# A change to a kernel

A Trainium2 kernel in raw Bass. Each change is traced through the code before it is run; then its result is given, and at the end why.

## The inputs

From the reference program:

~~~python
kernel_name = 'mk_recurrent_d1_jaxref_r4_f74a61'
~~~

The reference program's inputs, by name, type and shape:

~~~text
L0_attn_x: float32 [16, 512, 256]
L0_attn_W_down: float32 [256, 128]
L0_attn_b_down: float32 [128]
L0_attn_W_in: float32 [128, 512]
L0_attn_conv_w: float32 [256, 4]
L0_attn_conv_b: float32 [256]
L0_attn_W_x: float32 [256, 64]
L0_attn_W_dt: float32 [32, 256]
L0_attn_b_dt: float32 [256]
L0_attn_A_log: float32 [256, 16]
L0_attn_D_skip: float32 [256]
L0_attn_W_out: float32 [256, 128]
L0_attn_ln_g: float32 [128]
L0_attn_ln_b: float32 [128]
L0_attn_W_up: float32 [128, 256]
L0_attn_b_up: float32 [256]
L0_ffn_gate: float32 [256, 8]
L0_ffn_W1: float32 [8, 256, 512]
L0_ffn_b1: float32 [8, 512]
L0_ffn_W2: float32 [8, 512, 256]
L0_ffn_b2: float32 [8, 256]
~~~

## The kernel

This version passes the check below. Parts that the changes do not touch are left out, as marked.

~~~python
from contextlib import ExitStack
import concourse.bass as bass
from concourse import mybir
ALU = mybir.AluOpType
ACT = mybir.ActivationFunctionType
AX = mybir.AxisListType
F32 = mybir.dt.float32
BF16 = mybir.dt.bfloat16
I32 = mybir.dt.int32
U32 = mybir.dt.uint32
P = 128
NSEQ, L, D = 16, 512, 256
TT = L // P
KD = D // P
BD = 128
DIN = 256
NH = DIN // P
NST = 16
TAPS = 4
DTR = 32
E, HID = 8, 512
KH = HID // P
TOP_K = 2
EPS = 1e-5
PAIRS = NST // 2
TOKENS = NSEQ * L
UNIT = 8
NU = TOKENS // (UNIT * P)
RING = 4
ROW = D + 2
SLOTS = 512
ST = SLOTS // P
REGION = TOKENS + SLOTS
NO_TOKEN = float(1 << 20)
TILES = 3 * (NSEQ - 2)
assert TILES >= TOP_K * TOKENS // SLOTS + E
NT = TILES + 1
FRONT = ["V0", "V1", "Z0", "Z1", "X", "D0", "D1"]
FRONT_AT = {4: ["V0"], 5: ["V1"], 6: ["Z0", "Z1"], 9: ["X"], 11: ["D0", "D1"]}
BACK = ["M", "MT", "S0", "S1"]
BACK_AT = {5: ["M"], 7: ["MT"], 8: ["S0", "S1"]}
TILE_JOBS = ["h0", "h1", "h2", "h3", "T0", "T1", "o0", "o1"]
def tile_jobs(q, n):
    m = q * NST + n
    return [(x // 8, TILE_JOBS[x % 8]) for x in range(3 * m // 2, 3 * (m + 1) // 2)]
def build(nc, x, W_down, b_down, W_in, conv_w, conv_b, W_x, W_dt, b_dt, A_log, D_skip, W_out, ln_g, ln_b,
          W_up, b_up, gate, W1, b1, W2, b2, out, slots_dram, f_dram, s_dram):
    with ExitStack() as ctx:
        def sb(name, shape, dt=F32):
            return ctx.enter_context(nc.sbuf_tensor(name, shape, dt))
        def ps(name):
            return ctx.enter_context(nc.psum_tensor(name, [P, 512], F32))
        def sem(name):
            return ctx.enter_context(nc.semaphore(name))
# ... lines 55 to 77 left out
        before = sb("before", [P, P])
        ones = sb("ones", [P, P])
# ... lines 80 to 90 left out
        def part(*shape):
            nonlocal taken
            size = 1
            for k in shape:
                size *= k
            flat = shared[:, taken:taken + size]
            taken += size
            names = "abcd"[:len(shape)]
            if len(shape) == 1:
                return flat
            return flat.rearrange(f"p ({' '.join(names)}) -> p {' '.join(names)}",
                                  **{k: v for k, v in list(zip(names, shape))[1:]})
# ... lines 103 to 131 left out
        picked = sb("picked", [P, UNIT, E])
        weight = sb("weight", [P, UNIT, E])
        slot = sb("slot", [P, UNIT, E])
        is_hi = sb("is_hi", [P, UNIT, E])
        w_hi = sb("w_hi", [P, UNIT, E])
        w_lo = sb("w_lo", [P, UNIT, E])
        e_hi = sb("e_hi", [P, UNIT, E])
        small = sb("small", [P, 8, UNIT])
        slot_lo = sb("slot_lo", [P, RING, UNIT], U32)
        slot_hi = sb("slot_hi", [P, RING, UNIT], U32)
        next_slot = sb("next_slot", [P, E])
        iotas_i = sb("iotas_i", [P, 3 * E + 16 + NT], I32)
        iotas = sb("iotas", [P, 3 * E + 16 + NT])
        list_start = iotas[:, 0:E]
        token2 = iotas[:, E:2 * E]
        expert_no = iotas[:, 2 * E:3 * E]
        tile_marks = iotas[:, 3 * E:3 * E + 16]
        tile_no = iotas[:, 3 * E + 16:]
        counts = sb("counts", [P, E])
        tiles_in = sb("tiles_in", [P, E])
        tiles_end = sb("tiles_end", [P, E])
        over_mark = sb("over_mark", [P, E, 16])
        past = sb("past", [P, NT, E])
        tile_first = sb("tile_first", [P, NT])
        tile_row = sb("tile_row", [P, NT])
        xz = sb("xz", [P, 2, 2 * NH, L])
        xdbl = sb("xdbl", [64, L])
        bc = sb("bc", [96, 2, L], BF16)
        bc_rest = sb("bc_rest", [32, L])
        bc_mid = sb("bc_mid", [32, L], BF16)
        dt_v = sb("dt_v", [P, NH, L])
        dt_m = sb("dt_m", [P, NH, L])
        dt = sb("dt", [P, 2, NH, L])
        u_sb = sb("u_sb", [P, 2, NH, L])
        decay = sb("decay", [P, 2, NH, L])
        drive = sb("drive", [P, NH, L])
        state = sb("state", [P, 4, NH, L])
# ... lines 169 to 187 left out
        pM = ps("pM")
# ... lines 189 to 198 left out
        iotas_float = sem("iotas_float")
# ... lines 200 to 214 left out
        r_h_read = sem("r_h_read")
        r_step = sem("r_step")
        r_step2 = sem("r_step2")
        r_exp = sem("r_exp")
        r_mask = sem("r_mask")
        r_place = sem("r_place")
        r_place_read = sem("r_place_read")
# ... lines 222 to 291 left out
        def front_count(f, job):
            return f * len(FRONT) + FRONT.index(job) + 1
        def back_count(b, job):
            return b * len(BACK) + BACK.index(job) + 1
        def tile_pos(i, job):
            return 2 + i * len(TILE_JOBS) + TILE_JOBS.index(job) + 1
        def tile_of(k, q, t):
            return 6 * k + 3 * q + t, (q + t) % 2, 3 * k + (3 * q + t) // 2
        def later(s, n, back=4):
            return n >= back or not isinstance(s, int) or s > 0
# ... lines 302 to 306 left out
        def column(v, n):
            return v.rearrange("(c p) -> p c", p=P) if n > 1 else v.rearrange("(p c) -> p c", c=1)
# ... lines 309 to 331 left out
        def _(sp):
            def load_unit(u):
                if u >= RING:
                    sp.wait_ge(r_scattered[u % RING], 16 * 2 * UNIT * (u // RING))
                sp.dma_start(rows[u % RING][:, :, 0:D], x_units[u]).then_inc(x_loaded[u % RING], 16)
            def load_tile(i, buf):
                row = sp.value_load(tile_table[0:1, 0, bass.ds(i, 1)], min_val=0, max_val=E * REGION)
                e = sp.value_load(tile_table[0:1, 1, bass.ds(i, 1)], min_val=0, max_val=E - 1)
                sp.dma_start(slot_rows[buf], slots_dram[bass.ds(row, SLOTS), :].rearrange(
                    "(c p) w -> p c w", p=P)).then_inc(tile_loaded[buf], 16)
                sp.dma_start(w1[buf], W1[bass.ds(e, 1)].rearrange("o (k p) h -> p (o k) h", p=P)).then_inc(
                    tile_loaded[buf], 16)
                sp.dma_start(w2[buf], W2[bass.ds(e, 1)].rearrange("o (k p) d -> p (o k) d", p=P)).then_inc(
                    tile_loaded[buf], 16)
                sp.dma_start(b2_wide[buf], b2[bass.ds(e, 1)].rearrange("o d -> (o d)").partition_broadcast(P)).then_inc(
                    tile_loaded[buf], 16)
            def next_tile(i, buf):
                sp.wait_ge(y_ready, i - 1)
                load_tile(i, buf)
            def store_s(b):
                sp.wait_ge(s_ready, b + 1)
                sp.dma_start(s_seqs[b], s_out[:, :, :]).then_inc(s_stored, 16)
            def load_mix(d, buf):
                sp.dma_start(f_rows[buf], f_seqs[d]).then_inc(m_loaded[buf], 16)
                sp.dma_start(s_rows[buf], s_seqs[d]).then_inc(m_loaded[buf], 16)
                sp.dma_start(x_rows[buf], x_seqs[d]).then_inc(m_loaded[buf], 16)
            def store_mix(d, buf):
                sp.wait_ge(m_out, d + 1)
                sp.dma_start(out_seqs[d], o_rows[buf]).then_inc(m_stored[buf], 16)
# ... lines 361 to 378 left out
            for j in range(RING):
                sp.wait_ge(r_scattered[j], 16 * 2 * UNIT * (NU // RING))
            load_tile(0, 0)
            load_tile(1, 1)
# ... lines 383 to 411 left out
        def _(pe):
            mm = nc.tensor.matmul
            turn_banks = [pB[0], pB[1], pC, pY[0]]
            def turn_unit(u, j):
                pe.wait_ge(r_xn, u + 1)
                for k in range(KD):
                    for half in range(2):
                        bank = turn_banks[2 * k + half]
                        for c in range(4):
                            last = nc.tensor.transpose(bank[:, c * P:(c + 1) * P],
                                                       rows[j][:, 4 * half + c, k * P:(k + 1) * P], ident[:, :])
                        last.then_inc(r_turned, 1)
            def project_unit(u, j):
                pe.wait_ge(r_turn_read, 4 * u + 4)
                for c in range(UNIT):
                    for k in range(KD):
                        last = mm(pY[1][:, c * E:(c + 1) * E], xnT[j % 2][:, k, c * P:(c + 1) * P], w_gate[:, k, :],
                                  start=(k == 0), stop=(k == KD - 1))
                last.then_inc(r_logits, 1)
                for half in range(2):
                    for k in range(KD):
                        last = mm(pF[half][:, :], w_down[:, k, :], xnT[j % 2][:, k, half * L:(half + 1) * L],
                                  start=(k == 0), stop=(k == KD - 1))
                    last.then_inc(r_h, 1)
            def place_unit(u, j):
                pe.wait_ge(r_mask, u + 1)
                pe.wait_ge(r_h_read, 2 * u + 2)
                picks = mask[:, j % 2, :, :]
                mm(pM[:, 0:UNIT * E], before[:, :], picks.rearrange("p c e -> p (c e)"), start=True, stop=False,
                   skip_group_check=True)
                for c in range(UNIT):
                    if c < UNIT - 1:
                        mm(pM[:, (c + 1) * E:UNIT * E], ones[:, :],
                           picks[:, c, :].unsqueeze(1).broadcast_to([P, UNIT - 1 - c, E]),
                           start=False, stop=False, skip_group_check=True)
                    last = mm(pM[:, UNIT * E:(UNIT + 1) * E], ones[:, :], picks[:, c, :],
                              start=False, stop=(c == UNIT - 1), skip_group_check=True)
                last.then_inc(r_place, 1)
            def spread(s, q, n):
                g = s * NST + n
                if n == 0:
                    pe.wait_ge(split_step, 4 * (s + 1))
                    pe.wait_ge(bc_shifted, 2 * (s + 1))
                if later(s, n, 2):
                    pe.wait_ge(drive_ready, g - 1)
                mm(pB[n % 2][:, :], select[:, n, :], bc[:, q, :], start=True, stop=True).then_inc(b_wide_ready, 1)
                if later(s, n, 1):
                    pe.wait_ge(c_copied, g)
                mm(pC[:, :], select[:, NST + n, :], bc[:, q, :], start=True, stop=True).then_inc(c_wide_ready, 1)
            def add_up(s, pair):
                pe.wait_ge(paired, s * PAIRS + pair + 1)
                if pair == 0 and later(s, 0):
                    pe.wait_ge(y_read, s)
                for half in range(NH):
                    last = mm(pY[half][:, :], ident[:, :], state[:, 2 * pair % 4, half, :],
                              start=(pair == 0), stop=(pair == PAIRS - 1), skip_group_check=True)
                last.then_inc(summed, 1)
            def add_up_at(s, n, first=False):
                if n % 2 == 0 and (n >= 4 or not first):
                    add_up(s if n >= 4 else s - 1, (n - 4) // 2 % PAIRS)
            def front_job(f, q, job, back_done):
                if job != FRONT[0] or later(f, 0):
                    pe.wait_ge(front_drained, front_count(f, job) - 1)
                if back_done is not None:
                    pe.wait_ge(back_drained, back_done)
                i = int(job[1]) if len(job) > 1 else 0
                if job[0] == "V":
                    for t in range(TAPS):
                        last = mm(pM[:, :], w_conv[:, t, i * P:(i + 1) * P], h_all[:, f, t:t + L],
                                  start=(t == 0), stop=(t == TAPS - 1))
                elif job[0] == "Z":
                    last = mm(pM[:, :], w_in[:, DIN + i * P:DIN + (i + 1) * P], h_all[:, f, TAPS - 1:],
                              start=True, stop=True)
                elif job == "X":
                    pe.wait_ge(silu_done, f + 1)
                    for k in range(NH):
                        last = mm(pM[0:64, :], w_x[:, k, :], xz[:, q, k, :], start=(k == 0), stop=(k == NH - 1))
                else:
                    last = mm(pM[:, :], w_dt[32:64, i * P:(i + 1) * P], xdbl[32:64, :], start=True, stop=True)
                last.then_inc(front_filled, 1)
# ... lines 492 to 511 left out
            def turn_slots(buf):
                for k in range(KD):
                    for c in range(ST):
                        yield k, pF[k][:, c * P:(c + 1) * P], slot_rows[buf][:, c, k * P:(k + 1) * P]
            def expert_job(k, q, t, job):
# ... lines 517 to 535 left out
                else:
                    for c in range(2):
                        row_tile = 2 * part_no + c
                        for kk in range(KH):
                            last = mm(bank[:, c * D:(c + 1) * D], hT[buf][:, kk, row_tile * P:(row_tile + 1) * P],
                                      w2[buf][:, kk, :], start=(kk == 0), stop=(kk == KH - 1))
                last.then_inc(ffn_filled, 1)
            def sequence(s, q, k=None, first=False, last=False):
                f_done, b_done = (s + 1) * len(FRONT), None
                for n in range(NST):
                    spread(s, q, n)
                    add_up_at(s, n, first)
                    for job in [] if last else FRONT_AT.get(n, []):
                        front_job(s + 1, 1 - q, job, b_done)
                        f_done = front_count(s + 1, job)
                    for job in [] if first else BACK_AT.get(n, []):
                        back_job(s - 1, job, f_done)
                        b_done = back_count(s - 1, job)
                    if k is not None:
                        for t, job in tile_jobs(1 - q, n):
                            expert_job(k, 1 - q, t % 3, job)
            pe.wait_ge(dve_consts, 4)
            pe.wait_ge(taps_diag, TAPS * NH)
            for t in range(TAPS):
                for half in range(NH):
                    at = (t % 2) * DIN + half * P
                    last = mm(pF[t // 2][:, at:at + P], ones[:, :], tap_diag[:, t, half, :], start=True, stop=True)
                last.then_inc(taps_wide, 1)
            pe.wait_ge(lnb_wide, 1)
            pe.wait_ge(w_ready, n_small)
            mm(pM[:, 0:D], ln_b_wide[:, :], w_up[:, :], start=True, stop=True).then_inc(lnb_up, 1)
            pe.wait_ge(w_made, TAPS + 2)
            pe.wait_ge(consts_ready, n_consts)
            turn_unit(0, 0)
            project_unit(0, 0)
            def route_lap(lap, last=False):
                for j in range(RING):
                    u = lap * RING + j
                    if last and j == RING - 1:
                        place_unit(u, j)
                    else:
                        turn_unit(u + 1, (j + 1) % RING)
                        place_unit(u, j)
                        project_unit(u + 1, (j + 1) % RING)
            with pe.Fori(0, NU // RING - 1) as lap:
                route_lap(lap)
            route_lap(NU // RING - 1, last=True)
            pe.wait_ge(r_place_read, 2 * NU)
            pe.wait_ge(r_h_read, 2 * NU)
            for job in FRONT:
                front_job(0, 0, job, None)
            sequence(0, 0, first=True)
            pe.wait_ge(tile_loaded[0], 64)
            for k, dst, src in turn_slots(0):
                ins = nc.tensor.transpose(dst, src, ident[:, :])
                if dst is not None and k == 0:
                    last0 = ins
            last0.then_inc(ffn_filled, 1)
            ins.then_inc(ffn_filled, 1)
            with pe.Fori(0, NSEQ // 2 - 1) as k:
                sequence(2 * k + 1, 1, k)
                sequence(2 * k + 2, 0, k)
            sequence(NSEQ - 1, 1, last=True)
            add_up(NSEQ - 1, PAIRS - 2)
            add_up(NSEQ - 1, PAIRS - 1)
            for job in BACK:
                back_job(NSEQ - 1, job, NSEQ * len(FRONT))
        @block.scalar
        def _(act):
            act_fn, copy = nc.scalar.activation, nc.scalar.copy
            def rstd(count, step, stats, mv, log, dst):
                act.wait_ge(stats, 2 * count)
                act_fn(log, mv[:, :, 1], ACT.Ln, bias=eps_c[:, :]).then_inc(step, 1)
                act.wait_ge(step, 2 * count - 1)
                act_fn(dst, log, ACT.Exp, scale=-0.5).then_inc(step, 1)
            def unit_rstd(u):
                rstd(u + 1, r_rstd, r_stats, ln_mv, ln_log[:, :], ln_rstd[:, :])
            def drain_unit(u, j):
                for k in range(KD):
                    for half in range(2):
                        act.wait_ge(r_turned, 4 * u + 2 * k + half + 1)
                        copy(xnT[j % 2][:, k, half * L:(half + 1) * L], [pB[0], pB[1], pC, pY[0]][2 * k + half][:, :]
                             ).then_inc(r_turn_read, 1)
                for half in range(2):
                    act.wait_ge(r_h, 2 * u + half + 1)
                    act.sem_inc(act_passed, 1)
                    act_fn(h_all[:, 2 * u + half, TAPS - 1:], pF[half][:, :], ACT.Identity,
                           bias=b_down_c[:, :]).then_inc(r_h_read, 1)
            def unit_exp(u):
                act.wait_ge(r_step, 12 * u + 3)
                act_fn(lexp[:, :, :], lexp[:, :, :], ACT.Exp).then_inc(r_exp, 1)
            def c_copy(s, n):
                g = s * NST + n
                act.wait_ge(c_wide_ready, g + 1)
                if later(s, n, 2):
                    act.wait_ge(seen_ready, g - 1)
                copy(c_wide[:, n % 2, :], pC[:, :]).then_inc(c_copied, 1)
            def decays(s, q, n):
                g = s * NST + n
                if n == 0:
                    act.wait_ge(dt_ready, s + 1)
                if later(s, n, 2):
                    act.wait_ge(scanned, g - 1)
                for half in range(NH):
                    last = act_fn(decay[:, n % 2, half, 1:], dt[:, q, half, 1:], ACT.Exp,
                                  scale=a_neg[:, half, n:n + 1])
                last.then_inc(decay_ready, 1)
            def drain_slots(i, job, buf):
                part_no = int(job[1])
                act.wait_ge(ffn_filled, tile_pos(i - 1, job) if not isinstance(i, int) or i > 0 else part_no + 1)
                copy(slotT[buf][:, part_no, :], pF[part_no][:, :]).then_inc(ffn_free[part_no], 1)
            def expert_drain(k, q, t, job):
                i, buf, done = tile_of(k, q, t)
                part_no = int(job[1])
                if job[0] == "h":
                    at = TILE_JOBS.index(job)
                    act.wait_ge(ffn_filled, tile_pos(i, job))
                    if job == "h0":
                        act.wait_ge(b1_tile_ready, i + 1)
                    act_fn(hT[buf][:, part_no, :], pF[at % 2][:, :], ACT.Relu,
                           bias=b1_tile[:, buf, part_no:part_no + 1]).then_inc(ffn_free[at % 2], 1)
                elif job[0] == "T":
                    drain_slots(i + 1, job, 1 - buf)
# ... lines 659 to 672 left out
            def silu_front(f, q):
                act.wait_ge(front_drained, front_count(f, "Z1"))
                act_fn(xz[:, q, :, :], xz[:, q, :, :], ACT.Silu).then_inc(silu_done, 1)
            def shift_parts(f, q):
                act.wait_ge(split_step, 4 * (f + 1))
                copy(bc[32:64, q, :], bc_mid[:, :]).then_inc(bc_shifted, 1)
                copy(bc[64:96, q, :], bc_rest[:, :]).then_inc(bc_shifted, 1)
            def dt_exps(f, q):
                act.wait_ge(negabs_ready, f + 1)
                act_fn(u_sb[:, q, :, :], dt_m[:, :, :], ACT.Exp).then_inc(dt_exp, 1)
                act.wait_ge(dt_exp, f + 1)
                act_fn(dt[:, q, :, :], u_sb[:, q, :, :], ACT.Ln, bias=1.0).then_inc(dt_ln, 1)
            def back_copy(b, job):
                act.wait_ge(back_filled, back_count(b, job))
                src = pM[:, :].rearrange("p (c m) -> p c m", c=TT) if job == "M" else pM[:, :]
                copy(m_sb if job == "M" else mnT, src).then_inc(back_drained, 1)
            def front_step(f, q, n):
                for job in FRONT_AT.get(n, []):
                    front_drain(f, q, job)
                if n == 7:
                    silu_front(f, q)
                if n == 11:
                    shift_parts(f, q)
                if n == 12:
                    dt_exps(f, q)
            def back_step(b, n):
                if n == 5:
                    back_copy(b, "M")
                if n == 6:
                    rstd(b + 1, m_rstd_step, m_stats_step, m_mv, m_log[:, :], m_rstd[:, :])
                if n == 7:
                    back_copy(b, "MT")
            def sequence(s, q, k=None, first=False, last=False):
                for n in range(NST):
                    c_copy(s, n)
                    decays(s, q, n)
                    if not last:
                        front_step(s + 1, 1 - q, n)
                    if not first:
                        back_step(s - 1, n)
                    if k is not None:
                        for t, job in tile_jobs(1 - q, n):
                            expert_drain(k, 1 - q, t % 3, job)
            act.wait_ge(w_ready, n_small)
            act_fn(a_exp[:, :, :], a_log_c[:, :, :], ACT.Exp).then_inc(a_exp_ready, 1)
            act.wait_ge(a_exp_ready, 1)
            nc.scalar.mul(a_neg[:, :, :], a_exp[:, :, :], -1.0).then_inc(a_ready, 1)
            act.wait_ge(a_ready, 1)
            act.wait_ge(dve_consts, 4)
            unit_rstd(0)
            drain_unit(0, 0)
            def route_lap(lap, last=False):
                for j in range(RING):
                    u = lap * RING + j
                    if last and j == RING - 1:
                        unit_exp(u)
                    else:
                        unit_rstd(u + 1)
                        unit_exp(u)
                        drain_unit(u + 1, (j + 1) % RING)
            with act.Fori(0, NU // RING - 1) as lap:
                route_lap(lap)
            route_lap(NU // RING - 1, last=True)
            for n in range(NST):
                front_step(0, 0, n)
            sequence(0, 0, first=True)
            for job in ("T0", "T1"):
                drain_slots(0, job, 0)
            with act.Fori(0, NSEQ // 2 - 1) as k:
                sequence(2 * k + 1, 1, k)
                sequence(2 * k + 2, 0, k)
            sequence(NSEQ - 1, 1, last=True)
            for n in range(NST):
                back_step(NSEQ - 1, n)
            def silu_mix(d, buf):
                act.wait_ge(m_added, d + 1)
                act_fn(f_rows[buf][:, :, 0:D], f_rows[buf][:, :, 0:D], ACT.Silu).then_inc(m_silu, 1)
            with act.Fori(0, NSEQ // 2) as k:
                for buf in range(2):
                    silu_mix(2 * k + buf, buf)
        @block.vector
        def _(dve):
            tt, ts, stt = nc.vector.tensor_tensor, nc.vector.tensor_scalar, nc.vector.scalar_tensor_tensor
            reduce, vcopy = nc.vector.tensor_reduce, nc.vector.tensor_copy
            def statistics(count, step, n, src, stats, mv):
                for c in range(n):
                    last = nc.vector.bn_stats(stats[:, c, :], src(c))
                last.then_inc(step, 1)
                dve.wait_ge(step, 2 * count - 1)
                dve.sem_inc(dve_passed, 1)
                for c in range(n):
                    last = nc.vector.bn_aggr(mv[:, c, :], stats[:, c, :])
                last.then_inc(step, 1)
                dve.wait_ge(step, 2 * count)
            def normalise_unit(u, j, laps):
                dve.wait_ge(x_loaded[j], 16 * (laps + 1))
                statistics(u + 1, r_stats, UNIT, lambda c: rows[j][:, c, 0:D], ln_stats, ln_mv)
                dve.wait_ge(r_rstd, 2 * (u + 1))
                for c in range(UNIT):
                    last = ts(rows[j][:, c, 0:D], rows[j][:, c, 0:D], ln_mv[:, c, 0:1], ln_rstd[:, c:c + 1],
                              ALU.subtract, ALU.mult)
                last.then_inc(r_xn, 1)
            def wide(v):
                return v.unsqueeze(2).broadcast_to([P, UNIT, E])
            def route_unit(u, j):
                lmax, lsum, linv, psum_k, guarded, pinv, hi, both = (small[:, i, :] for i in range(8))
                count = 12 * u
                def step(ins):
                    nonlocal count
                    ins.then_inc(r_step, 1)
                    count = count + 1
                    dve.wait_ge(r_step, count)
                dve.wait_ge(r_logits, u + 1)
                step(vcopy(logits[:, :, :], pY[1][:, 0:UNIT * E].rearrange("p (c e) -> p c e", c=UNIT)))
                step(reduce(lmax, logits[:, :, :], AX.X, ALU.max))
                step(tt(lexp[:, :, :], logits[:, :, :], wide(lmax), ALU.subtract))
                dve.wait_ge(r_exp, u + 1)
                step(reduce(lsum, lexp[:, :, :], AX.X, ALU.add))
                step(nc.vector.reciprocal(linv, lsum))
                step(tt(prob[:, :, :], lexp[:, :, :], wide(linv), ALU.mult))
                rivals = prob[:, :, :].unsqueeze(2).broadcast_to([P, UNIT, E, E])
                own = prob[:, :, :].unsqueeze(3).broadcast_to([P, UNIT, E, E])
                tt(above, rivals, own, ALU.is_gt)
                step(tt(equal, rivals, own, ALU.is_equal))
                low = lower[:, :, :].rearrange("p i j -> p (i j)").unsqueeze(1).broadcast_to([P, UNIT, E * E])
                flat = "p c i j -> p c (i j)"
                step(tt(equal.rearrange(flat), equal.rearrange(flat), low, ALU.mult))
                step(tt(above, above, equal, ALU.add))
                step(reduce(rank[:, :, :], above, AX.X, ALU.add))
                ts(mask[:, j % 2, :, :], rank[:, :, :], float(TOP_K), None, ALU.is_lt).then_inc(r_mask, 1)
                dve.wait_ge(r_mask, u + 1)
                step(tt(picked[:, :, :], mask[:, j % 2, :, :], prob[:, :, :], ALU.mult))
                step(reduce(psum_k, picked[:, :, :], AX.X, ALU.add))
                count = 13 * u
                def step2(ins):
                    nonlocal count
                    ins.then_inc(r_step2, 1)
                    count = count + 1
                    dve.wait_ge(r_step2, count)
                step2(ts(guarded, psum_k, 1e-12, None, ALU.max))
                step2(nc.vector.reciprocal(pinv, guarded))
                tt(weight[:, :, :], picked[:, :, :], wide(pinv), ALU.mult)
                dve.wait_ge(r_place, u + 1)
                tt(slot[:, :, :], pM[:, 0:UNIT * E].rearrange("p (c e) -> p c e", c=UNIT),
                   next_slot[:, :].unsqueeze(1).broadcast_to([P, UNIT, E]), ALU.add).then_inc(r_place_read, 1)
                dve.wait_ge(r_place_read, 2 * u + 1)
                step2(tt(next_slot[:, :], pM[:, UNIT * E:(UNIT + 1) * E], next_slot[:, :], ALU.add))
                dve.sem_inc(r_place_read, 1)
                step2(tt(slot[:, :, :], slot[:, :, :], mask[:, j % 2, :, :], ALU.mult))
                reduce(both, slot[:, :, :], AX.X, ALU.add)
                step2(reduce(hi, slot[:, :, :], AX.X, ALU.max))
                tt(slot_lo[:, j, :], both, hi, ALU.subtract)
                vcopy(slot_hi[:, j, :], hi)
                step2(tt(is_hi[:, :, :], slot[:, :, :], wide(hi), ALU.is_equal))
                tt(e_hi[:, :, :], is_hi[:, :, :], expert_no.unsqueeze(1).broadcast_to([P, UNIT, E]), ALU.mult)
                step2(tt(w_hi[:, :, :], is_hi[:, :, :], weight[:, :, :], ALU.mult))
                step2(tt(w_lo[:, :, :], weight[:, :, :], w_hi[:, :, :], ALU.subtract))
                step2(vcopy(rows[j][:, :, D], token2))
                step2(ts(token2, token2, float(2 * UNIT * P), None, ALU.add))
                step2(reduce(rows[j][:, :, D + 1], e_hi[:, :, :], AX.X, ALU.add))
                step2(reduce(gate_hi[:, bass.ds(u * UNIT, UNIT)], w_hi[:, :, :], AX.X, ALU.add))
                step2(reduce(gate_lo[:, bass.ds(u * UNIT, UNIT)], w_lo[:, :, :], AX.X, ALU.add))
                dve.sem_inc(r_slots, 1)
            def make_table():
                count = 0
                def step(ins):
                    nonlocal count
                    ins.then_inc(table_step, 1)
                    count += 1
                    dve.wait_ge(table_step, count)
                def tiles_by(v):
                    return v.unsqueeze(1).broadcast_to([P, NT, E])
                step(tt(counts[:, :], next_slot[:, :], list_start, ALU.subtract))
                step(tt(over_mark[:, :, :], counts[:, :].unsqueeze(2).broadcast_to([P, E, 16]),
                        tile_marks.unsqueeze(1).broadcast_to([P, E, 16]), ALU.is_gt))
                step(reduce(tiles_in[:, :], over_mark[:, :, :], AX.X, ALU.add))
                step(nc.vector.tensor_tensor_scan(tiles_end[:, :], ones[:, 0:E], tiles_in[:, :], 0.0,
                                                  ALU.mult, ALU.add))
                step(tt(past[:, :, :], tile_no.unsqueeze(2).broadcast_to([P, NT, E]), tiles_by(tiles_end[:, :]),
                        ALU.is_ge))
                step(reduce(tile_expert[:, :], past[:, :, :], AX.X, ALU.add))
                step(tt(past[:, :, :], past[:, :, :], tiles_by(tiles_end[:, :]), ALU.mult))
                step(reduce(tile_first[:, :], past[:, :, :], AX.X, ALU.max))
                step(tt(tile_row[:, :], tile_no, tile_first[:, :], ALU.subtract))
# ... lines 857 to 863 left out
            def pair_up(s, pair):
                dve.wait_ge(seen_ready, s * NST + 2 * pair + 2)
                a = 2 * pair % 4
                tt(state[:, a, :, :], state[:, a, :, :], state[:, a + 1, :, :], ALU.add).then_inc(paired, 1)
            def pair_up_at(s, n, first=False):
                if n % 2 == 1 and (n >= 3 or not first):
                    pair_up(s if n >= 3 else s - 1, (n - 3) // 2 % PAIRS)
            def scan(s, q, n):
# ... lines 872 to 877 left out
                tt(drive[:, :, :], u_sb[:, q, :, :],
                   pB[n % 2][:, :].unsqueeze(1).broadcast_to([P, NH, L]), ALU.mult).then_inc(drive_ready, 1)
                dve.wait_ge(drive_ready, g + 1)
                dve.wait_ge(decay_ready, g + 1)
# ... lines 882 to 887 left out
                nc.vector.tensor_tensor_scan(state[:, n % 4, :, :].rearrange(flat),
                                             decay[:, n % 2, :, :].rearrange(flat),
                                             drive[:, :, :].rearrange(flat),
                                             0.0, ALU.mult, ALU.add).then_inc(scanned, 1)
            def pick_bias(i, buf):
                dve.wait_ge(b1_ready, 16)
                ts(expert_is[:, :], expert_no, tile_expert[:, bass.ds(i, 1)], None, ALU.is_equal).then_inc(b1_step, 1)
                dve.wait_ge(b1_step, 2 * i + 1)
                tt(b1_pick[:, :, :], b1_c[:, :, :].rearrange("p e c -> p c e"),
                   expert_is[:, :].unsqueeze(1).broadcast_to([P, KH, E]), ALU.mult).then_inc(b1_step, 1)
                dve.wait_ge(b1_step, 2 * i + 2)
                reduce(b1_tile[:, buf, :], b1_pick[:, :, :], AX.X, ALU.add).then_inc(b1_tile_ready, 1)
            def expert_drain(k, q, t, job):
                i, buf, done = tile_of(k, q, t)
# ... lines 902 to 906 left out
                if job == "o0":
# ... lines 908 to 911 left out
                    dve.wait_ge(index_step, i + 1)
                    tt(y_index[:, buf, :], slot_rows[buf][:, :, D], is_high[:, :], ALU.add).then_inc(index_ready, 1)
                dve.wait_ge(ffn_filled, tile_pos(i, job))
                tt(y_rows[buf][:, 2 * part_no:2 * part_no + 2, :], pF[at % 2][:, :].rearrange("p (c d) -> p c d", c=2),
                   b2_wide[buf].unsqueeze(1).broadcast_to([P, 2, D]), ALU.add).then_inc(ffn_free[at % 2], 1)
                if job == "o1":
                    dve.wait_ge(ffn_free[1], 1 + 4 * i + at // 2 + 1)
                    dve.wait_ge(ffn_free[0], 1 + 4 * i + at // 2 + 1)
                    dve.sem_inc(y_ready, 1)
            def front_step(f, q, n):
                if n == 12:
                    dve.wait_ge(front_drained, front_count(f, "D1"))
                    if later(f, 0):
                        dve.wait_ge(u_ready, f)
                    stt(dt_m[:, :, :], dt_v[:, :, :], -1.0, dt_v[:, :, :], ALU.mult, ALU.min).then_inc(
                        negabs_ready, 1)
                if n == 13:
                    dve.wait_ge(dt_exp, f + 1)
                    ts(dt_m[:, :, :], u_sb[:, q, :, :], 1.0, 1.0, ALU.add, ALU.subtract).then_inc(onep_ready, 1)
                if n == 14:
                    dve.wait_ge(dt_rest, 2 * (f + 1))
                    stt(dt[:, q, :, :], dt_v[:, :, :], 0.0, dt_m[:, :, :], ALU.max, ALU.add).then_inc(dt_ready, 1)
            def skip_term(b, qb):
                dve.wait_ge(summed, PAIRS * (b + 1))
                for half in range(NH):
                    last = stt(skip[:, half, :], xz[:, qb, half, :], d_skip_c[:, half:half + 1],
                               pY[half][:, :], ALU.mult, ALU.add)
                last.then_inc(y_read, 1)
            def back_step(b, n):
# ... lines 941 to 948 left out
                if n == 8:
                    dve.wait_ge(s_stored, 16 * (b + 1))
                    for j in range(2):
                        dve.wait_ge(back_filled, back_count(b, f"S{j}"))
                        tt(s_out[:, 2 * j:2 * j + 2, :], pM[:, :].rearrange("p (c d) -> p c d", c=2),
                           up_const[:, :].unsqueeze(1).broadcast_to([P, 2, D]), ALU.add).then_inc(back_drained, 1)
                    dve.wait_ge(back_drained, back_count(b, "S1"))
                    dve.sem_inc(s_ready, 1)
            def sequence(s, q, k=None, first=False, last=False):
                for n in range(NST):
                    pair_up_at(s, n, first)
                    if n == 3 and not first:
                        skip_term(s - 1, 1 - q)
                    scan(s, q, n)
                    if not last:
                        front_step(s + 1, 1 - q, n)
                    if not first:
                        back_step(s - 1, n)
                    if k is not None:
                        for t, job in tile_jobs(1 - q, n):
                            expert_drain(k, 1 - q, t % 3, job)
            nc.vector.memset(ones[:, :], 1.0).then_inc(dve_consts, 1)
            nc.vector.memset(eps_c[:, :], EPS).then_inc(dve_consts, 1)
            nc.vector.memset(h_all[:, :, 0:TAPS - 1], 0.0).then_inc(dve_consts, 1)
            nc.vector.memset(decay[:, :, :, 0:1], 0.0).then_inc(dve_consts, 1)
            dve.wait_ge(w_ready, n_small)
            dve.wait_ge(dve_consts, 4)
            dve.wait_ge(consts_ready, n_consts)
            vcopy(iotas[:, :], iotas_i[:, :]).then_inc(iotas_float, 1)
            for t in range(TAPS):
                for half in range(NH):
                    ts(tap_diag[:, t, half, :], ident[:, :], conv_w_c[:, half, t:t + 1], None, ALU.mult).then_inc(
                        taps_diag, 1)
            ts(ln_b_wide[:, :], ones[:, :], ln_b_c[:, :], None, ALU.mult).then_inc(lnb_wide, 1)
            for t in range(TAPS):
                dve.wait_ge(taps_wide, 2 * (t // 2) + 2)
                at = (t % 2) * DIN
                tt(w_conv[:, t, :], w_in[:, 0:DIN], pF[t // 2][:, at:at + DIN], ALU.mult).then_inc(w_made, 1)
            dve.wait_ge(lnb_up, 1)
            tt(up_const[:, :], up_const[:, :], pM[:, 0:D], ALU.add).then_inc(w_made, 1)
            ts(w_up_g[:, :], w_up[:, :], ln_g_c[:, :], None, ALU.mult).then_inc(w_made, 1)
            dve.wait_ge(w_made, TAPS + 2)
            dve.wait_ge(iotas_float, 1)
            vcopy(next_slot[:, :], list_start).then_inc(iotas_float, 1)
            nc.vector.memset(pad_rows, 0.0).then_inc(pads_made, 1)
            dve.wait_ge(pads_made, 1)
            nc.vector.memset(pad_rows[:, :, D], NO_TOKEN).then_inc(pads_made, 1)
            dve.wait_ge(iotas_float, 2)
            normalise_unit(0, 0, 0)
            def route_lap(lap, last=False):
                for j in range(RING):
                    u = lap * RING + j
                    if not last or j < RING - 1:
                        normalise_unit(u + 1, (j + 1) % RING, lap + (j + 1) // RING)
                    route_unit(u, j)
            with dve.Fori(0, NU // RING - 1) as lap:
                route_lap(lap)
            route_lap(NU // RING - 1, last=True)
            make_table()
            for n in range(NST):
                front_step(0, 0, n)
            sequence(0, 0, first=True)
            pick_bias(0, 0)
            with dve.Fori(0, NSEQ // 2 - 1) as k:
                sequence(2 * k + 1, 1, k)
                sequence(2 * k + 2, 0, k)
            sequence(NSEQ - 1, 1, last=True)
            pair_up(NSEQ - 1, PAIRS - 1)
            skip_term(NSEQ - 1, 1)
            for n in range(NST):
                back_step(NSEQ - 1, n)
            def mix(d, k, buf):
                dve.wait_ge(m_loaded[buf], 48 * (k + 1))
                both = f_rows[buf]
                for c in range(TT):
                    last = ts(both[:, c, 0:D], both[:, c, 0:D], gate_lo[:, bass.ds(d * TT + c, 1)], None, ALU.mult)
                last.then_inc(m_weighted, 1)
                dve.wait_ge(m_weighted, d + 1)
                for c in range(TT):
                    last = stt(both[:, c, 0:D], both[:, c, D:], gate_hi[:, bass.ds(d * TT + c, 1)], both[:, c, 0:D],
                               ALU.mult, ALU.add)
                last.then_inc(m_added, 1)
            def finish(d, k, buf, stored):
                if stored:
                    dve.wait_ge(m_stored[buf], 16 * k)
                dve.wait_ge(m_mixed, d + 1)
                tt(o_rows[buf], s_rows[buf], x_rows[buf], ALU.add).then_inc(m_out, 1)
            for buf in range(2):
                mix(buf, 0, buf)
# ... lines 1038 to 1043 left out
        def _(pool):
            tt, copy = nc.gpsimd.tensor_tensor, nc.gpsimd.tensor_copy
            def scatter_unit(u, j):
                pool.wait_ge(r_slots, u + 1)
                pool.sem_inc(pool_passed, 1)
                for c in range(UNIT):
                    for index in (slot_lo, slot_hi):
                        nc.gpsimd.indirect_dma_start(
                            slots_dram, bass.IndirectOffsetOnAxis(ap=index[:, j, c:c + 1], axis=0),
                            rows[j][:, c, :], None).then_inc(r_scattered[j], 16)
            def scatter_tile(k, q, t):
                i, buf, done = tile_of(k, q, t)
                pool.wait_ge(index_ready, i + 1)
                pool.wait_ge(y_ready, i + 1)
                pool.sem_inc(pool_passed, 1)
                for c in range(ST):
                    nc.gpsimd.indirect_dma_start(
                        f_dram, bass.IndirectOffsetOnAxis(ap=y_index[:, buf, c:c + 1], axis=0),
                        y_rows[buf][:, c, :], None, bounds_check=2 * TOKENS - 1,
                        oob_is_err=False).then_inc(y_scattered[buf], 16)
            def see(s, n):
                g = s * NST + n
                pool.wait_ge(scanned, g + 1)
                pool.wait_ge(c_copied, g + 1)
                tt(state[:, n % 4, :, :], state[:, n % 4, :, :],
                   c_wide[:, n % 2, :].unsqueeze(1).broadcast_to([P, NH, L]), ALU.mult).then_inc(seen_ready, 1)
            def front_step(f, q, n):
                if n == 10:
# ... lines 1072 to 1074 left out
                    pool.wait_ge(split_step, 4 * f + 1)
                    tt(bc_rest[:, :], xdbl[0:32, :], bc[0:32, q, :], ALU.subtract).then_inc(split_step, 1)
                    pool.wait_ge(split_step, 4 * f + 2)
                    pool.sem_inc(pool_passed, 1)
                    copy(bc_mid[:, :], bc_rest[:, :]).then_inc(split_step, 1)
                    pool.wait_ge(split_step, 4 * f + 3)
                    tt(bc_rest[:, :], bc_rest[:, :], bc_mid[:, :], ALU.subtract).then_inc(split_step, 1)
                if n == 13:
                    pool.wait_ge(onep_ready, f + 1)
                    tt(dt_m[:, :, :], u_sb[:, q, :, :], dt_m[:, :, :], ALU.subtract).then_inc(dt_rest, 1)
                    pool.wait_ge(dt_rest, 2 * f + 1)
                    pool.wait_ge(dt_ln, f + 1)
                    tt(dt_m[:, :, :], dt_m[:, :, :], dt[:, q, :, :], ALU.add).then_inc(dt_rest, 1)
                if n == 14:
                    pool.wait_ge(dt_ready, f + 1)
                    pool.wait_ge(silu_done, f + 1)
                    tt(u_sb[:, q, :, :], dt[:, q, :, :], xz[:, q, 0:NH, :], ALU.mult).then_inc(u_ready, 1)
            def gate_y(b, qb):
                pool.wait_ge(y_read, b + 1)
                tt(skip[:, :, :], skip[:, :, :], xz[:, qb, NH:, :], ALU.mult).then_inc(gated, 1)
            def sequence(s, q, k=None, first=False, last=False):
                for n in range(NST):
                    if n == 3 and not first:
                        gate_y(s - 1, 1 - q)
                    see(s, n)
                    if not last:
                        front_step(s + 1, 1 - q, n)
                    if k is not None:
                        for t, job in tile_jobs(1 - q, n):
                            if job == "o1":
                                scatter_tile(k, 1 - q, t % 3)
            nc.gpsimd.memset(ident[:, :], 0.0).then_inc(pool_memset, 1)
            nc.gpsimd.memset(before[:, :], 1.0).then_inc(pool_memset, 1)
            nc.gpsimd.memset(select[:, :, :], 0.0).then_inc(pool_memset, 1)
            nc.gpsimd.memset(lower[:, :, :], 1.0).then_inc(pool_memset, 1)
# ... lines 1110 to 1145 left out
            def mix(d, buf):
                pool.wait_ge(m_silu, d + 1)
                tt(s_rows[buf], s_rows[buf], f_rows[buf][:, :, 0:D], ALU.mult).then_inc(m_mixed, 1)
            with pool.Fori(0, NSEQ // 2) as k:
                for buf in range(2):
                    mix(2 * k + buf, buf)
_INS = ["L0_attn_x", "L0_attn_W_down", "L0_attn_b_down", "L0_attn_W_in", "L0_attn_conv_w", "L0_attn_conv_b",
# ... lines 1153 to 1155 left out
def kernel(**inputs):
# ... lines 1157 to 1162 left out
    for name in _INS:
        a = _np.ascontiguousarray(inputs[name])
        arrays[f"in_{name}_dram"] = a
        args.append(nc.dram_tensor(f"in_{name}_dram", a.shape, _mybir.dt.from_np(a.dtype), kind="ExternalInput").ap())
    args.append(nc.dram_tensor("out_0_dram", (NSEQ, L, D), _mybir.dt.from_np(_np.dtype("float32")),
                               kind="ExternalOutput").ap())
    f32 = _mybir.dt.from_np(_np.dtype("float32"))
    args.append(nc.dram_tensor("slots_dram", (E * REGION + SLOTS, ROW), f32).ap())
    args.append(nc.dram_tensor("f_dram", (TOP_K * TOKENS, D), f32).ap())
    args.append(nc.dram_tensor("s_dram", (TOKENS, D), f32).ap())
# ... lines 1173 to 1176 left out
~~~

## The check

Each version is built for the chip and then run in the instruction-level simulator with its race detector on. The run must end, and the outputs must be finite and agree with the reference within bounds. A version can fail by a data race, a semaphore race, a deadlock, NaN or inf, wrong values, a read of memory that it has not written, or a refusal by the build. The simulator fills memory that was never written with NaN and refuses most reads of bytes that still belong to an earlier tile.

## Change 1, to the kernel above

~~~diff
--- before.py
+++ after.py
@@ -147,6 +147,8 @@
         expert_no = iotas[:, 2 * E:3 * E]
         tile_marks = iotas[:, 3 * E:3 * E + 16]
         tile_no = iotas[:, 3 * E + 16:]
+        tile_ends = sb("tile_ends", [P, E, UNIT])
+        restart = sb("restart", [P, E, UNIT])
         counts = sb("counts", [P, E])
         tiles_in = sb("tiles_in", [P, E])
         tiles_end = sb("tiles_end", [P, E])
@@ -428,6 +430,8 @@
                         last = mm(pY[1][:, c * E:(c + 1) * E], xnT[j % 2][:, k, c * P:(c + 1) * P], w_gate[:, k, :],
                                   start=(k == 0), stop=(k == KD - 1))
                 last.then_inc(r_logits, 1)
+                if not isinstance(u, int) or u > 0:
+                    pe.wait_ge(r_h_read, 2 * u)
                 for half in range(2):
                     for k in range(KD):
                         last = mm(pF[half][:, :], w_down[:, k, :], xnT[j % 2][:, k, half * L:(half + 1) * L],
@@ -435,18 +439,10 @@
                     last.then_inc(r_h, 1)
             def place_unit(u, j):
                 pe.wait_ge(r_mask, u + 1)
-                pe.wait_ge(r_h_read, 2 * u + 2)
                 picks = mask[:, j % 2, :, :]
-                mm(pM[:, 0:UNIT * E], before[:, :], picks.rearrange("p c e -> p (c e)"), start=True, stop=False,
-                   skip_group_check=True)
-                for c in range(UNIT):
-                    if c < UNIT - 1:
-                        mm(pM[:, (c + 1) * E:UNIT * E], ones[:, :],
-                           picks[:, c, :].unsqueeze(1).broadcast_to([P, UNIT - 1 - c, E]),
-                           start=False, stop=False, skip_group_check=True)
-                    last = mm(pM[:, UNIT * E:(UNIT + 1) * E], ones[:, :], picks[:, c, :],
-                              start=False, stop=(c == UNIT - 1), skip_group_check=True)
-                last.then_inc(r_place, 1)
+                mm(pM[:, 0:UNIT * E], before[:, :], picks.rearrange("p c e -> p (c e)"), start=True, stop=True)
+                mm(pM[:, UNIT * E:2 * UNIT * E], ones[:, :], picks.rearrange("p c e -> p e c"),
+                   start=True, stop=True).then_inc(r_place, 1)
             def spread(s, q, n):
                 g = s * NST + n
                 if n == 0:
@@ -571,16 +567,14 @@
             def route_lap(lap, last=False):
                 for j in range(RING):
                     u = lap * RING + j
-                    if last and j == RING - 1:
-                        place_unit(u, j)
-                    else:
+                    place_unit(u, j)
+                    if not last or j < RING - 1:
                         turn_unit(u + 1, (j + 1) % RING)
-                        place_unit(u, j)
                         project_unit(u + 1, (j + 1) % RING)
             with pe.Fori(0, NU // RING - 1) as lap:
                 route_lap(lap)
             route_lap(NU // RING - 1, last=True)
-            pe.wait_ge(r_place_read, 2 * NU)
+            pe.wait_ge(r_place_read, NU)
             pe.wait_ge(r_h_read, 2 * NU)
             for job in FRONT:
                 front_job(0, 0, job, None)
@@ -724,11 +718,9 @@
             def route_lap(lap, last=False):
                 for j in range(RING):
                     u = lap * RING + j
-                    if last and j == RING - 1:
-                        unit_exp(u)
-                    else:
+                    unit_exp(u)
+                    if not last or j < RING - 1:
                         unit_rstd(u + 1)
-                        unit_exp(u)
                         drain_unit(u + 1, (j + 1) % RING)
             with act.Fori(0, NU // RING - 1) as lap:
                 route_lap(lap)
@@ -764,9 +756,10 @@
                     last = nc.vector.bn_aggr(mv[:, c, :], stats[:, c, :])
                 last.then_inc(step, 1)
                 dve.wait_ge(step, 2 * count)
-            def normalise_unit(u, j, laps):
+            def measure_unit(u, j, laps):
                 dve.wait_ge(x_loaded[j], 16 * (laps + 1))
                 statistics(u + 1, r_stats, UNIT, lambda c: rows[j][:, c, 0:D], ln_stats, ln_mv)
+            def normalise_unit(u, j):
                 dve.wait_ge(r_rstd, 2 * (u + 1))
                 for c in range(UNIT):
                     last = ts(rows[j][:, c, 0:D], rows[j][:, c, 0:D], ln_mv[:, c, 0:1], ln_rstd[:, c:c + 1],
@@ -774,8 +767,8 @@
                 last.then_inc(r_xn, 1)
             def wide(v):
                 return v.unsqueeze(2).broadcast_to([P, UNIT, E])
-            def route_unit(u, j):
-                lmax, lsum, linv, psum_k, guarded, pinv, hi, both = (small[:, i, :] for i in range(8))
+            lmax, lsum, linv, psum_k, guarded, pinv, hi, both = (small[:, i, :] for i in range(8))
+            def choose_unit(u, j):
                 count = 12 * u
                 def step(ins):
                     nonlocal count
@@ -803,7 +796,8 @@
                 dve.wait_ge(r_mask, u + 1)
                 step(tt(picked[:, :, :], mask[:, j % 2, :, :], prob[:, :, :], ALU.mult))
                 step(reduce(psum_k, picked[:, :, :], AX.X, ALU.add))
-                count = 13 * u
+            def weigh_unit(u, j):
+                count = 14 * u
                 def step2(ins):
                     nonlocal count
                     ins.then_inc(r_step2, 1)
@@ -813,11 +807,17 @@
                 step2(nc.vector.reciprocal(pinv, guarded))
                 tt(weight[:, :, :], picked[:, :, :], wide(pinv), ALU.mult)
                 dve.wait_ge(r_place, u + 1)
-                tt(slot[:, :, :], pM[:, 0:UNIT * E].rearrange("p (c e) -> p c e", c=UNIT),
-                   next_slot[:, :].unsqueeze(1).broadcast_to([P, UNIT, E]), ALU.add).then_inc(r_place_read, 1)
-                dve.wait_ge(r_place_read, 2 * u + 1)
-                step2(tt(next_slot[:, :], pM[:, UNIT * E:(UNIT + 1) * E], next_slot[:, :], ALU.add))
-                dve.sem_inc(r_place_read, 1)
+                of_tile = pM[:, UNIT * E:2 * UNIT * E]
+                step2(nc.vector.tensor_tensor_scan(tile_ends[:, :, :].rearrange("p e c -> p (e c)"),
+                                                   restart[:, :, :].rearrange("p e c -> p (e c)"),
+                                                   of_tile, 0.0, ALU.mult, ALU.add))
+                step2(tt(tile_ends[:, :, :], tile_ends[:, :, :],
+                         next_slot[:, :].unsqueeze(2).broadcast_to([P, E, UNIT]), ALU.add))
+                vcopy(next_slot[:, :], tile_ends[:, :, UNIT - 1])
+                step2(tt(slot[:, :, :], pM[:, 0:UNIT * E].rearrange("p (c e) -> p c e", c=UNIT),
+                         tile_ends[:, :, :].rearrange("p e c -> p c e"), ALU.add))
+                tt(slot[:, :, :], slot[:, :, :], of_tile.rearrange("p (e c) -> p c e", c=UNIT), ALU.subtract).then_inc(r_place_read, 1)
+                dve.wait_ge(r_place_read, u + 1)
                 step2(tt(slot[:, :, :], slot[:, :, :], mask[:, j % 2, :, :], ALU.mult))
                 reduce(both, slot[:, :, :], AX.X, ALU.add)
                 step2(reduce(hi, slot[:, :, :], AX.X, ALU.max))
@@ -990,17 +990,25 @@
             dve.wait_ge(w_made, TAPS + 2)
             dve.wait_ge(iotas_float, 1)
             vcopy(next_slot[:, :], list_start).then_inc(iotas_float, 1)
+            nc.vector.memset(restart[:, :, :], 1.0).then_inc(iotas_float, 1)
+            dve.wait_ge(iotas_float, 3)
+            nc.vector.memset(restart[:, :, 0:1], 0.0).then_inc(iotas_float, 1)
             nc.vector.memset(pad_rows, 0.0).then_inc(pads_made, 1)
             dve.wait_ge(pads_made, 1)
             nc.vector.memset(pad_rows[:, :, D], NO_TOKEN).then_inc(pads_made, 1)
-            dve.wait_ge(iotas_float, 2)
-            normalise_unit(0, 0, 0)
+            dve.wait_ge(iotas_float, 4)
+            measure_unit(0, 0, 0)
+            normalise_unit(0, 0)
             def route_lap(lap, last=False):
                 for j in range(RING):
                     u = lap * RING + j
-                    if not last or j < RING - 1:
-                        normalise_unit(u + 1, (j + 1) % RING, lap + (j + 1) // RING)
-                    route_unit(u, j)
+                    there_is_next = not last or j < RING - 1
+                    if there_is_next:
+                        measure_unit(u + 1, (j + 1) % RING, lap + (j + 1) // RING)
+                    choose_unit(u, j)
+                    if there_is_next:
+                        normalise_unit(u + 1, (j + 1) % RING)
+                    weigh_unit(u, j)
             with dve.Fori(0, NU // RING - 1) as lap:
                 route_lap(lap)
             route_lap(NU // RING - 1, last=True)
~~~

### Trace

1. The diff, hunk by hunk.
 - New SBUF tiles `tile_ends` and `restart`, each [P, 8, 8] fp32, 256 bytes per partition.
 - `project_unit` gains `pe.wait_ge(r_h_read, 2 * u)` before it writes pF.
 - `place_unit` loses its `r_h_read` wait. Its chain of matmuls becomes two, into pM columns 0:64 and 64:128.
 - PE route lap: `place_unit(u)` now precedes `turn_unit(u+1)`. The closing wait becomes `r_place_read >= NU`.
 - ACT route lap: `unit_exp(u)` now precedes `unit_rstd(u+1)`.
 - DVE: `normalise_unit` splits into measure and normalise, and `route_unit` into `choose_unit` and `weigh_unit`. The `small` views are hoisted. The base `13 * u` becomes `14 * u`. The slot arithmetic is rewritten around a scan.
 - DVE prologue: two memsets of `restart`, with `iotas_float` reaching 4. The DVE lap is reordered.

2. New tiles. Growth is 512 bytes per partition, which is small. `restart` is set to 1.0 (`iotas_float` 3), waited for, then column 0 of each expert is set to 0.0 (4), and `wait_ge(iotas_float, 4)` precedes `measure_unit(0, 0, 0)`. `tile_ends` is first written by the scan, then read. No unwritten read shows.

3. Do the two matmuls into pM disturb each other? Both use start=True, stop=True in one bank, on disjoint columns. By the Trainium skill's PSUM page, a `first_mm` matmul clears written-bits of the bank and not data, and neither result is accumulated onto later. Columns 0:64 therefore keep the within-tile prefix. Closed.

4. Slot arithmetic. `picks.rearrange("p c e -> p e c")` puts per-tile counts in columns 64 + e*8 + c. The scan computes state = restart*state + count, and restart is 0 at c = 0, so each expert begins afresh. Adding `next_slot` gives inclusive ends. `slot` = prefix + ends - own count, which equals prefix + base + counts of earlier tiles. `next_slot` takes the end at c = 7. This matches the old meaning. Each of these vector instructions has one tensor input from PSUM, which is allowed, and none runs on GpSimd.

5. Can the reordered engines deadlock? Take u = 0. PE `project_unit(0)` gives `r_logits` 1 and `r_h` 2. DVE measures unit 1 and makes 3 steps in `choose_unit(0)`. ACT, after draining unit 0, meets `r_step >= 3`, does the exp, then `unit_rstd(1)`, whose statistics already exist. DVE reaches `r_mask` 1, which frees `place_unit(0)`, then normalises unit 1 on `r_rstd >= 4`. PE turns unit 1 on `r_xn >= 2`. Each wait has an earlier supplier, and the same shape holds for u = 4 and for the last unit 7, which skips the next unit.

6. Banks without their old waits. pF: `project_unit(1)` waits `r_h_read >= 2`, which is both halves of unit 0. pM: `place_unit(1)` needs `r_mask` 2, and DVE issues that mask only after `dve.wait_ge(r_place_read, 1)`. That increment is on the last pM read in issue order, and the vector engine is a strict FIFO. pY[1]: unit 0's logits copy is waited for before `r_mask` 1. The turn banks: `project_unit(0)` waited for `r_turn_read` 4. All closed.

7. `r_step` in `choose_unit`: copy 1, max 2, subtract 3, sum 4, reciprocal 5, prob 6, equal 7, lower 8, above 9, rank 10, picked 11, psum_k 12. The base `12 * u` matches.

8. `r_step2` in `weigh_unit`: does `14 * u` match? Counting the wrapped calls: guarded 1, pinv 2, scan 3, `tile_ends` add 4, `slot` 5, `slot` times mask 6, `hi` 7, `is_hi` 8, `w_hi` 9, `w_lo` 10, the token copy 11, `token2` 12, `rows[..., D + 1]` 13, `gate_hi` 14, `gate_lo` 15. The old body had guarded, pinv, `next_slot` and the same last ten, 13 in all, agreeing with its base of 13. The new body drops one and adds three: 15. The base is 14, so the disagreement is real.

9. Running it. Unit 0: base 0, each wait equals its own increment, and the semaphore ends at 15. Unit 1: base 14. `step2(ts(guarded, psum_k, ...))` will raise the semaphore to 16, but waits for 15, already true. The next instruction, `reciprocal(pinv, guarded)`, is issued with nothing holding it for `guarded`. Its own wait is for 16, which only the `guarded` step supplies. `tt(weight, picked, wide(pinv))` follows with `pinv` not awaited; `r_place` comes from PE, and it stands after that instruction anyway. The slack grows with u: at unit 4 the base is 56 against a true 60, and at unit 7 it is 98 against 105, so by then each wait is seven instructions late.

10. Does something else order those pairs? All are on the vector engine. The Trainium skill's VectorE page states that the pipeline drain does not make a same-engine read-after-write safe without a semaphore, and that stale reads were measured. No other wait stands between `guarded` and the reciprocal. At unit 1 the scan's wait for 17 is likewise met by pinv's increment, so `tile_ends` may be read by the add before the scan lands. The pair is unordered on every schedule.

11. Could this count as a semaphore race or a hang? Only DVE increments `r_step2` in the printed lines, in order, and waits are too low, never too high, so nothing stalls. The damage is to the memory that the waits were meant to guard.

12. Forecast. Algebra, banks and engine order hold. The certain fault is the `14 * u` base against 15 increments, first met at unit 1 between the write of `guarded` and its read by the reciprocal. Wrong values could follow, but the race detector should report the unordered access first.

Verdict before the run: it fails with a data race (chance of passing: 4 in 100).

### Result

The version failed with a data race.

~~~text
RaceCondition: Single-core race (core 0)
READ(small) without proper synchronization with prior op WRITE(small) which is DVE instruction #148, but this READ is only synchronized with DVE instructions through #139.
Prior Instruction I-3600 : DVE TensorScalarPtr out=[dt.float32@small_set+32:[[64, 128], [1, 8]]] in=[dt.float32@small_set+24:[[64, 128], [1, 8]], 0.000000000001] op0=AluOpType.max reverse0=False op1=AluOpType.bypass reverse1=False apply_transpose=False is_tensor_scalar_addr=False is_scalar_tensor_tensor=False is_tensor_tensor_scan=False negate_second_output=False  update:S[r_step2]++1
Current Instruction I-3602 : DVE Reciprocal wait:S[r_step2]>=15 out=[dt.float32@small_set+40:[[64, 128], [1, 8]]] in=[dt.float32@small_set+32:[[64, 128], [1, 8]]]  update:S[r_step2]++1
~~~

## Trying a fix

Step 8 found this fault and step 9 its first victim. I-3600 is unit 1's `guarded` write (#148) and I-3602 its reciprocal. The latter's `r_step2 >= 15` comes from base 14 plus 1, a count unit 0 already reached. The base must be `15 * u`.

~~~diff
--- before.py
+++ after.py
@@ -798,5 +798,5 @@
                 step(reduce(psum_k, picked[:, :, :], AX.X, ALU.add))
             def weigh_unit(u, j):
-                count = 14 * u
+                count = 15 * u
                 def step2(ins):
                     nonlocal count
~~~

With fifteen increments per unit and base `15 * u`, every `step2` wait equals its own increment: unit 1 waits for 16 after `guarded`, and unit 7 ends at 120. No tile or semaphore is added. The remaining risk is a fault the race hid, in the scan over `pM`, the reordered laps or a left-out line that counts `r_step2`. The printed bank hand-overs and the slot algebra hold, so that risk is small. Chance of passing: 90 in 100.

The patched version passed the check.

The run confirms the cure: the patched version passed the whole check, though it was not run on a chip. The new base's multiplier equals the true number of increments in one unit, so each `step2` wait again needs its own increment, as the starting kernel's waits did. Nothing of the change is given up, and no order beyond that is added. The other printed bases, `12 * u` and those of the reworked waits, needed no mending.

## Why change 1 failed

The deciding rule is that a wait orders only the increments it needs: one already satisfied by an earlier unit holds nothing for the present one. The message and the code show this. In the starting kernel the write of `guarded` and its reciprocal were ordered because `13 * u` matched 13 increments.

A chip would likely be harmed (not run): the Trainium skill's VectorE page says the drain does not make a same-engine read-after-write safe.

The trace in hindsight. Step 8 decided it, and steps 9 and 10 followed the miscount to the very pair named.

Step 4 is false in one phrase: "Each of these vector instructions has one tensor input from PSUM". The `tile_ends` add and the `vcopy` of `next_slot` take none; the conclusion that they are legal stands. Step 9's "seven instructions late" holds only as seven increments: instructions such as the `e_hi` product carry no `r_step2` increment, so the distance in instructions can be greater.

Step 10's second pair, the scan's `tile_ends` and its add, has the same cause and is ordered in the patched version. Its pass also bears out, in the simulator, steps 3 to 6 on the two pM matmuls, the slot arithmetic and the new engine order. Step 5's claim that each wait has an earlier supplier rested in part on left-out lines, since the calls of `load_unit` and `scatter_unit` are not printed; the steps that decided the verdict rested on printed lines.

To carry over. When a rewrite adds or removes instructions in a body whose semaphore waits start from a per-trip base, recount the increments in one trip and compare the total with the base's multiplier; a multiplier too low lets waits be met early from the second trip on, and one too high asks for increments that have not been made.
